# A change to a kernel

A Trainium2 kernel in raw Bass. Each change is traced through the code before it is run; then its result is given, and at the end why.

## The inputs

The reference program's inputs, by name, type and shape:

~~~text
L0_attn_x: float32 [8, 2048, 512]
L0_attn_Wa: float32 [512, 512]
L0_attn_Wx: float32 [512, 512]
L0_attn_ba: float32 [512]
L0_attn_bx: float32 [512]
L0_attn_Lam: float32 [512]
L0_ffn_Wq: float32 [512, 512]
L0_ffn_routers: float32 [255, 512]
L0_ffn_leaf_keys: float32 [256, 512]
L0_ffn_leaf_values: float32 [256, 512]
L0_ffn_Wout_w: float32 [512, 512]
L0_ffn_Wout_b: float32 [512]
~~~

## The kernel

This version passes the check below. Parts that the changes do not touch are left out, as marked.

~~~python
import numpy as np
import concourse.bass as bass
from concourse import mybir
from contextlib import ExitStack
def macaron_kernel(
    nc: bass.Bass,
    x_in: bass.AP,
    w_a: bass.AP,
    w_x: bass.AP,
    b_a: bass.AP,
    b_x: bass.AP,
    lam: bass.AP,
# ... lines 13 to 18 left out
):
    fp32, fp16, i32, u32 = mybir.dt.float32, mybir.dt.float16, mybir.dt.int32, mybir.dt.uint32
# ... lines 21 to 24 left out
    P = 128
    B, T, D = x_in.shape
    NODES = routers.shape[0]
    LEAVES = leaf_values.shape[0]
    HALF = LEAVES // 2
    DEPTH = LEAVES.bit_length() - 1
    KD = D // P
    KL = LEAVES // P
    GT = 512
    TILES = GT // P
    GROUPS = B * T // GT
    PER_SEQ = T // GT
    BANKS = 8
    SQ = 32
    QUADS = P // SQ
    MOVED = 16 * QUADS * QUADS
    UNROLL = 4
    D_LAST, P_LAST, LAST_G = GROUPS - 3, GROUPS - 2, GROUPS - 1
# ... lines 43 to 47 left out
    XN = 2.0 ** 8
    ROOT = 2.0 ** 7
    HIDDEN_SCALE = ROOT * 2.0 ** (DEPTH - 1)
# ... lines 51 to 61 stand in the diff
    out_g = out.rearrange("b t d -> (b t) d").rearrange("(g t p) d -> g p t d", t=TILES, p=P)
    ctx = ExitStack()
    with ctx:
        def sb(name, shape, dt=fp32):
            return ctx.enter_context(nc.sbuf_tensor(name, shape, dt))
        def sem(name):
            return ctx.enter_context(nc.semaphore(name))
        bank = [ctx.enter_context(nc.psum_tensor(f"bank{i}", [P, 512], fp32)) for i in range(BANKS)]
        x_rows = [sb(f"x_rows{i}", [P, TILES, D]) for i in range(2)]
        res = [sb(f"res{i}", [P, TILES, D]) for i in range(UNROLL)]
# ... lines 72 to 84 stand in the diff
        leaf1h, leaf1l = sb("leaf1h", [P, KL, GT], fp16), sb("leaf1l", [P, KL, GT], fp16)
        leaf3h, leaf3l = sb("leaf3h", [P, KL, GT], fp16), sb("leaf3l", [P, KL, GT], fp16)
        tanh_r = [sb(f"tanh_r{i}", [P, GT]) for i in range(2)]
        tanh_i = [sb(f"tanh_i{i}", [P, GT]) for i in range(2)]
        decay = sb("decay", [P, KD, GT])
        root = sb("root", [P, KD, GT])
        state = sb("state", [P, KD, GT])
        carry = sb("carry", [P, KD])
        wah, wal = sb("wah", [P, KD, D], fp16), sb("wal", [P, KD, D], fp16)
        wxh, wxl = sb("wxh", [P, KD, D], fp16), sb("wxl", [P, KD, D], fp16)
# ... lines 95 to 106 left out
        sign_row, one = sb("sign_row", [1, P]), sb("one", [1, 1])
# ... lines 108 to 121 left out
        loaded_routers, loaded_wq, loaded_leaves, loaded_wout, loaded_bias, loaded_gates, loaded_cols = map(
            sem, ("loaded_routers", "loaded_wq", "loaded_leaves", "loaded_wout", "loaded_bias",
                  "loaded_gate_weights", "loaded_columns"))
        loaded_x = [sem("loaded_x0"), sem("loaded_x1")]
        stored = [sem(f"stored{i}") for i in range(UNROLL)]
        constants, differences, setup_dve = map(sem, ("constants", "leaf_differences", "setup_dve"))
        sign_made, sign_read, routers_moved = map(sem, ("sign_made", "sign_read", "routers_moved"))
        lam_done, leaves_moved, wout_moved = map(sem, ("lam_done", "leaves_moved", "wout_moved"))
        setup_pe = sem("setup_pe")
        PE_SIGN, PE_ROUTERS, PE_W1, PE_LEAVES, PE_WOUT0, PE_WOUT1, PE_W2 = range(1, 8)
        peaked, peak_known, scale_known, w_hi, w_lo = map(sem, (
            "peaked", "peak_known", "scale_known", "w_hi", "w_lo"))
        W1_PEAK, GATES_PEAK, W2_PEAK = 1, 2, 3
# ... lines 135 to 141 stand in the diff
        r_out, i_out, y_t = map(sem, ("r_preact", "i_preact", "y_transposed"))
        n1_hi, n2_hi, n3_hi = map(sem, ("n1_hi", "n2_hi", "n3_hi"))
        tanh1, tanh3 = map(sem, ("gates1", "gates3"))
        leaf1_hi, leaf3_hi = map(sem, ("leaf1_hi", "leaf3_hi"))
# ... lines 146 to 153 stand in the diff
        moment = [sem(f"moment{n}") for n in (1, 2, 3)]
# ... lines 155 to 162 stand in the diff
        RELEASES = [None] * (N3_T + KD)
# ... lines 164 to 173 stand in the diff
        def by_token(cols, k):
            return cols[:, :, k, :].rearrange("p q (t j) -> p t q j", t=TILES)
        def split_view(columns):
            return columns.rearrange("p (t q j) -> p t q j", q=QUADS, t=TILES)
        block = ctx.enter_context(nc.Block())
        def wait(eng, semaphore, per_group, g, k):
            if isinstance(g, int) and (g < 0 or per_group * g + k <= 0):
                return
            eng.wait_ge(semaphore, per_group * g + k)
# ... lines 183 to 195 left out
        def _(sp):
            sp.dma_start(routers_s[:, 0, :], routers[0:P, :]).then_inc(loaded_routers, 16)
            sp.dma_start(routers_s[0:NODES - P, 1, :], routers[P:NODES, :]).then_inc(loaded_routers, 16)
            sp.dma_start(x_rows[0][:, :, :], x_g[0, :, :, :]).then_inc(loaded_x[0], 16)
# ... lines 200 to 212 stand in the diff
            def store(g, slot):
                for h in range(2):
# ... lines 215 to 232 stand in the diff
                sp.wait_ge(stored[slot], 32 * (GROUPS // UNROLL))
        @block.gpsimd
        def _(pool):
# ... lines 236 to 238 left out
            nc.gpsimd.affine_select(out=ident[:, :], in_=ident[:, :], compare_op=ALU.not_equal, fill=1.0,
                                    base=0, pattern=[[-1, P]], channel_multiplier=1).then_inc(constants, 1)
            pool.wait_ge(loaded_leaves, 32)
            nc.gpsimd.tensor_tensor(odd_s, odd_s, even_s, ALU.subtract).then_inc(differences, 1)
            def normalise(n, rows, g, into, free):
                mv = moments[n]
                wait(pool, moment[n], TILES, g, TILES)
                wait(pool, normed[n], TILES, g, 0)
                pass_waits(pool)
                nc.gpsimd.tensor_scalar(var_eps[n][:, :], mv[:, :, 1], XN ** -2, EPS * XN ** -2,
                                        ALU.mult, ALU.add).then_inc(row_scale[n], 1)
                nc.gpsimd.tensor_scalar(neg_mean[n][:, :], mv[:, :, 0], -1.0, 0.0,
                                        ALU.mult, ALU.add).then_inc(row_scale[n], 1)
# ... lines 252 to 255 left out
                wait(pool, free, KD, g, 0)
                pass_waits(pool)
                for t in range(TILES):
                    nc.gpsimd.tensor_scalar(into[:, t, :], rows[:, t, :], neg_mean[n][:, t:t + 1],
                                            rstd[n][:, t:t + 1], ALU.add, ALU.mult).then_inc(normed[n], 1)
            def overall_peak(count, cols):
                pool.wait_ge(peaked, count)
# ... lines 263 to 275 stand in the diff
            overall_peak(W1_PEAK, W1_COL)
            overall_peak(GATES_PEAK, GATE_COLS)
            columns1_lo(0)
            overall_peak(W2_PEAK, W2_COL)
            def step(s, m, b, c, d, n):
# ... lines 281 to 297 stand in the diff
        @block.scalar
        def _(act):
            act.dma_start(wq_s[:, :, :], w_q.rearrange("(k p) d -> p k d", p=P)).then_inc(loaded_wq, 16)
# ... lines 301 to 310 left out
            for j in range(2):
                nc.scalar.activation(leaves_t[:, 2 * j:2 * j + 2, :].rearrange("p k n -> p (k n)"),
                                     bank[4 + j][:, :], ACT.Copy).then_inc(leaves_moved, 1)
            for k in range(KD):
                act.wait_ge(setup_pe, (PE_WOUT0, PE_WOUT1)[k // 2])
                nc.scalar.activation(wout_t[:, k, :], bank[2 + k][:, :], ACT.Copy).then_inc(wout_moved, 1)
# ... lines 317 to 322 left out
            def weights_hi(ready, parts):
                act.wait_ge(scale_known, ready)
# ... lines 325 to 329 left out
            def split_hi(src_sem, per, base, g, k, hi, hi_sem):
                wait(act, src_sem, per, g, k + 1)
                nc.scalar.activation(hi, bank[(base + k) % BANKS][:, :], ACT.Copy).then_inc(hi_sem, 1)
            def r_gate(g, c):
                wait(act, r_out, KD, g, c + 1)
                wait(act, decayed, KD, g, c - 1)
                nc.scalar.activation(tanh_r[c % 2][:, :], bank[R_BANK[c]][:, :], ACT.Tanh,
                                     bias=ba_half[:, c:c + 1],
                                     scale=act_scale[:, W_A:W_A + 1]).then_inc(r_tanh, 1)
            def r_decay(g, c):
                wait(act, r_tanh, KD, g, c + 1)
                wait(act, scanned, KD, g - 1, c + 1)
                nc.scalar.activation(decay[:, c, :], tanh_r[c % 2][:, :], ACT.Exp,
                                     bias=log_a[:, c:c + 1], scale=-0.5 * LOG_C).then_inc(decayed, 1)
            def r_root(g, c):
                wait(act, decayed, KD, g, c + 1)
                wait(act, scaled, KD, g - 1, c + 1)
                nc.scalar.activation(root[:, c, :], decay[:, c, :], ACT.Square).then_inc(squared, 1)
                wait(act, squared, KD, g, c + 1)
                nc.scalar.activation(root[:, c, :], root[:, c, :], ACT.Relu, scale=-ROOT_SCALE,
                                     bias=root_bias[:, :]).then_inc(rest, 1)
# ... lines 351 to 357 stand in the diff
                wait(act, logits, 2, g, j + 1)
                wait(act, tree, TREE, g, 0)
                nc.scalar.activation(gates[:, 2 * j:2 * j + 2, :].rearrange("p t n -> p (t n)"),
# ... lines 361 to 379 stand in the diff
            def gates_and_decay(g, c):
                r_gate(g, c)
                i_gate(g, c)
                r_decay(g, c)
                r_root(g, c)
# ... lines 385 to 390 stand in the diff
                head = isinstance(s, int) and s == 0
                if head:
# ... lines 393 to 449 stand in the diff
        def _(dve):
            done = [0]
            def link(ins):
# ... lines 453 to 466 left out
            nc.vector.tensor_copy(sign[:, :], bank[7][:, 0:1]).then_inc(sign_read, 1)
            nc.vector.memset(routers_t[:, :, NODES:LEAVES], 0.0).then_inc(routers_moved, 1)
            dve.wait_ge(setup_pe, PE_ROUTERS)
            for k in range(KD):
                nc.vector.tensor_copy(routers_t[:, k, 0:NODES], bank[k][:, 0:NODES]).then_inc(routers_moved, 1)
            def split_lo(hi_sem, per, base, g, k, hi, lo, lo_sem):
                wait(dve, hi_sem, per, g, k + 1)
                nc.vector.tensor_tensor(lo, bank[(base + k) % BANKS][:, :], hi, ALU.subtract)\
                  .then_inc(lo_sem, 1)
            def row_stats(n, g, t, rows):
                nc.vector.bn_stats(stats[n][:, t, :], rows[:, t, :]).then_inc(stat[n], 1)
            def row_moments(n, g):
                wait(dve, normed[n], TILES, g, 0)
# ... lines 480 to 483 left out
            def add_and_stats(n, g, base, ffn, added, rows_in, rows, scale):
                for t in range(TILES):
                    wait(dve, ffn, TILES, g, t + 1)
                    src = bank[(base + t) % BANKS][:, :]
                    if scale is None:
                        nc.vector.tensor_tensor(rows[:, t, :], src, rows_in[:, t, :], ALU.add).then_inc(added, 1)
                    else:
                        nc.vector.scalar_tensor_tensor(rows[:, t, :], src, scale, rows_in[:, t, :],
                                                       ALU.mult, ALU.add).then_inc(added, 1)
                    if t:
                        wait(dve, added, TILES, g, t)
                        row_stats(n, g, t - 1, rows)
                wait(dve, added, TILES, g, TILES)
                row_stats(n, g, TILES - 1, rows)
                row_moments(n, g)
            def tree(g, gates, probs, leaf, tanhs, tree_sem, leaf_t):
                wait(dve, tanhs, 2, g, 2)
                count = 0
                for level in range(DEPTH - 1):
# ... lines 503 to 506 left out
                    if level == DEPTH - 2:
                        wait(dve, leaf_t, KL, g, 0)
# ... lines 509 to 512 left out
                    for side, sign_of in ((1, 1.0), (0, -1.0)):
# ... lines 514 to 516 left out
                        else:
                            nc.vector.scalar_tensor_tensor(under[:, :, :, side], t, sign_of,
                                                           probs[:, :, n:2 * n], ALU.add, ALU.mult)\
                              .then_inc(tree_sem, 1)
                        count += 1
                wait(dve, tree_sem, TREE, g, count)
                nc.vector.scalar_tensor_tensor(leaf[:, :, HALF:LEAVES], gates[:, :, HALF - 1:NODES], 1.0,
# ... lines 524 to 539 stand in the diff
                for c in range(KD):
                    wait(dve, scaled, KD, g, c + 1)
                    nc.vector.tensor_tensor_scan(state[:, c, :], decay[:, c, :], state[:, c, :],
                                                 0.0 if first else carry[:, c:c + 1],
                                                 ALU.mult, ALU.add).then_inc(scanned, 1)
                wait(dve, scanned, KD, g, KD)
                nc.vector.tensor_copy(carry[:, :], state[:, :, GT - 1]).then_inc(carried, 1)
            def finish(g, rows):
                for t in range(TILES):
                    wait(dve, ffn3, TILES, g, t + 1)
                    nc.vector.scalar_tensor_tensor(rows[:, t, :], bank[(Y3 + t) % BANKS][:, :],
                                                   ffn_scale[:, :], rows[:, t, :],
                                                   ALU.mult, ALU.add).then_inc(added3, 1)
            def input_stats(g, parity):
                if isinstance(g, int):
                    dve.wait_ge(loaded_x[parity], 16 * (g // 2 + 1))
                else:
                    dve.wait_ge(loaded_x[parity], 8 * (g - parity) + 16)
# ... lines 558 to 577 stand in the diff
            nc.vector.tensor_scalar(bx_half[:, :], bx_half[:, :], 0.5, None, ALU.mult)
            def set_scale(peak_count, cols):
                dve.wait_ge(peak_known, peak_count)
                link(nc.vector.tensor_scalar(peak_all[:, cols], peak_all[:, cols], 2.0 ** -96, 2.0 ** 96,
# ... lines 582 to 591 left out
            def weights_lo(ready, parts):
                dve.wait_ge(w_hi, ready)
# ... lines 594 to 596 left out
                last.then_inc(w_lo, 1)
# ... lines 598 to 612 left out
            def combine_w2():
# ... lines 614 to 622 left out
                link(nc.vector.tensor_scalar(ffn_scale[:, :], w_inv[:, W2_COL],
                                             0.5 / (2.0 * HIDDEN_SCALE), None, ALU.mult))
                set_scale(GATES_PEAK, GATE_COLS)
            def decay_bias():
                dve.wait_ge(lam_done, 3)
# ... lines 628 to 637 stand in the diff
                head = isinstance(s, int) and s == 0
                if head:
# ... lines 640 to 690 stand in the diff
                scale_input(LAST_G, c)
            scan(LAST_G, LAST_G % PER_SEQ == 0)
            finish(D_LAST, rows_d)
            add_and_stats(2, LAST_G, Y_T, y_t, added2, rows_l, rows_l, None)
            tree(P_LAST, gate3, prob3, leaf3, tanh3, tree3, leaf3_t)
            wait(dve, logits3, 2, LAST_G, 0)
            for k in range(KD):
# ... lines 698 to 704 stand in the diff
            finish(LAST_G, rows_l)
        @block.tensor
        def _(pe):
# ... lines 708 to 712 left out
            for k in range(KD):
                ch = slice(k * P, k * P + P)
# ... lines 715 to 728 left out
            for k in range(KD):
                ch, at_ = slice(k * P, k * P + P), k % 2 * LEAVES
# ... lines 731 to 758 left out
            def by_chunk(semaphore, chunks, g, first=True):
                def ready(k):
# ... lines 761 to 763 left out
            def transposes_to_channels(g, base, rows, ready, done_sem, free):
                for k in range(KD):
                    free(k)
                    if k == 0:
                        wait(pe, ready, TILES, g, TILES)
                    for t in range(TILES):
                        last = nc.tensor.transpose(bank[(base + k) % BANKS][:, t * P:t * P + P],
                                                   rows[:, t, k * P:k * P + P], ident[:, :])
                    last.then_inc(done_sem, 1)
            def tree_logits(g, base, nh, nl, hi, lo, done_sem, free):
                for j in range(2):
# ... lines 775 to 782 left out
                    last.then_inc(done_sem, 1)
            def leaf_transposes(g, base, leaf, tree_sem, done_sem, free):
                for k in range(KL):
                    free(k)
                    wait(pe, tree_sem, TREE, g, TREE - 1 + k)
                    for t in range(TILES):
                        last = nc.tensor.transpose(bank[(base + k) % BANKS][:, t * P:t * P + P],
                                                   leaf[:, t, k * P:k * P + P], ident[:, :])
                    last.then_inc(done_sem, 1)
            def ffn_out(g, base, lh, ll, hi, lo, done_sem, free):
                for t in range(TILES):
                    free(t)
                    tok = slice(t * P, t * P + P)
                    products(bank[(base + t) % BANKS][:, :],
                             [(lh[:, k, tok], w[:, k, :]) for k in range(KL) for w in (w2h, w2l)],
                             [(ll[:, k, tok], w2h[:, k, :]) for k in range(KL)],
# ... lines 799 to 807 stand in the diff
                    if before:
                        wait(pe, before[0], before[1], before[2], before[3] + 1)
                    return
                before = job - BANKS
                while RELEASES[before % JOBS] is None:
                    before -= BANKS
                lag, release, per, k = RELEASES[before % JOBS]
# ... lines 815 to 835 stand in the diff
                for t in range(TILES):
                    free(s, Y_T + t)
                    if t == 0:
                        wait(pe, scanned, KD, g, KD)
                    for c in range(KD):
                        last = nc.tensor.transpose(bank[(Y_T + t) % BANKS][:, c * P:c * P + P],
                                                   state[:, c, t * P:t * P + P], ident[:, :])
# ... lines 843 to 907 stand in the diff
def kernel(**inputs):
    import concourse.bacc as bacc
# ... lines 910 to 921 left out
~~~

## The check

Each version is built for the chip and then run in the instruction-level simulator with its race detector on. The run must end, and the outputs must be finite and agree with the reference within bounds. A version can fail by a data race, a semaphore race, a deadlock, NaN or inf, wrong values, a read of memory that it has not written, or a refusal by the build. The simulator fills memory that was never written with NaN and refuses most reads of bytes that still belong to an earlier tile. The race detector takes semaphore waits and drains, with what follows from them, as order. Queue order serves between TensorE's matmuls and transposes, except in the row-tile case below; on another engine it does not order a compute instruction's write after an earlier compute instruction's read, whatever the distance. It also counts as data races, when nothing orders them, two engines on one PSUM bank and 32-partition quadrant, reads included; two matmuls from different row tiles of one tiling mode into one bank and quadrant; and two Pool instructions in which different Q7 cores both read or both write the same 16 partitions, the cores being counted from each operand's start partition. A wait on an engine's compute instruction covers its earlier compute instructions. Most reads of SBUF or PSUM bytes last written under another tensor's name are refused, padding included.

## Change 1, to the kernel above

~~~diff
--- before.py
+++ after.py
@@ -51,11 +51,10 @@
     TOP = 14
     EXPONENT = 0x7F800000
     ROOT_SCALE = (0.5 / XN) ** 2
-    LOGITS1, Y_T, LEAF1_T, LOGITS3, Y1, LEAF3_T, Y3, N2_T = 0, 4, 18, 20, 22, 27, 32, 36
-    R_JOB, I_JOB = [2, 10, 17, 26], [8, 11, 16, 29]
-    JOBS = 40
-    N3_T = 44
-    LEAF3_T_LATE = 26
+    LOGITS1, Y_T, LOGITS3, LEAF1_T, Y1, LEAF3_T, Y3 = 0, 2, 6, 8, 14, 24, 28
+    R_JOB, I_JOB = [10, 12, 18, 20], [11, 13, 19, 21]
+    JOBS = 32
+    N3_T = 36
     R_BANK, I_BANK = ([j % BANKS for j in jobs] for jobs in (R_JOB, I_JOB))
     assert JOBS % BANKS == 0
     x_g = x_in.rearrange("b t d -> (b t) d").rearrange("(g t p) d -> g p t d", t=TILES, p=P)
@@ -72,13 +71,12 @@
         norm1 = sb("norm1", [P, TILES, D])
         norm2 = sb("norm2", [P, TILES, D])
         norm3 = sb("norm3", [P, TILES, D])
-        squares = sb("squares", [P, QUADS, KD, TILES * SQ])
+        squares, squares_b = (sb(n, [P, QUADS, KD, TILES * SQ]) for n in ("squares", "squares_b"))
+        cols2 = sb("cols2", [P, QUADS, KD, TILES * SQ])
         cols1, cols3 = (n[:, :, :].rearrange("p q (k n) -> p q k n", k=KD) for n in (norm1, norm3))
         n1h, n1l = sb("n1h", [P, KD, GT], fp16), sb("n1l", [P, KD, GT], fp16)
         n3h, n3l = sb("n3h", [P, KD, GT], fp16), sb("n3l", [P, KD, GT], fp16)
-        n2h = [sb(f"n2h{i}", [P, KD, GT], fp16) for i in range(2)]
-        n2l = [sb(f"n2l{i}", [P, KD, GT], fp16) for i in range(2)]
-        n2f = sb("n2f", [P, KD, GT])
+        n2h, n2l = sb("n2h", [P, KD, GT], fp16), sb("n2l", [P, KD, GT], fp16)
         gate1, gate3 = sb("gate1", [P, TILES, LEAVES]), sb("gate3", [P, TILES, LEAVES])
         prob1, prob3 = sb("prob1", [P, TILES, HALF]), sb("prob3", [P, TILES, HALF])
         leaf1, leaf3 = sb("leaf1", [P, TILES, LEAVES]), sb("leaf3", [P, TILES, LEAVES])
@@ -135,7 +133,7 @@
         W1_READY, W2_READY, GATES_READY = 1, 2, 3
         GATE_COLS, W1_COL, W2_COL = slice(W_A, W_X + 1), slice(W_1, W_1 + 1), slice(W_2, W_2 + 1)
         passed = sem("waits_passed")
-        n2_t, n3_t = map(sem, ("n2_transposed", "n3_transposed"))
+        n3_t = sem("n3_transposed")
         logits1, logits3 = map(sem, ("logits1", "logits3"))
         leaf1_t, leaf3_t = map(sem, ("leaf1_transposed", "leaf3_transposed"))
         ffn1, ffn3 = map(sem, ("ffn1_out", "ffn3_out"))
@@ -146,8 +144,7 @@
         r_tanh, i_tanh, decayed, squared, rest = map(sem, (
             "r_tanh", "i_tanh", "decayed", "squared", "one_minus_square"))
         rooted = sem("rooted")
-        n2_lo = sem("n2_lo")
-        squared_up, squared_up3 = map(sem, ("squares_transposed", "squares3_transposed"))
+        squared_up1, squared_up2, squared_up3 = (sem(f"squares{n}_transposed") for n in (1, 2, 3))
         leaf1_lo, leaf3_lo = map(sem, ("leaf1_lo", "leaf3_lo"))
         added1, added2, added3 = map(sem, ("added1", "added2", "added3"))
         stat = [sem(f"stat{n}") for n in (1, 2, 3)]
@@ -155,8 +152,8 @@
         tree1, tree3 = sem("tree1"), sem("tree3")
         gated, scaled, scanned = map(sem, ("gated", "scaled", "scanned"))
         carried = sem("carried")
-        moved, moved3 = map(sem, ("squares_moved", "squares3_moved"))
-        n1_lo, n3_lo = map(sem, ("n1_lo", "n3_lo"))
+        moved1, moved2, moved3 = (sem(f"squares{n}_moved") for n in (1, 2, 3))
+        n1_lo, n2_lo, n3_lo = map(sem, ("n1_lo", "n2_lo", "n3_lo"))
         row_scale = [sem(f"row_scale{n}") for n in (1, 2, 3)]
         normed = [sem(f"normed{n}") for n in (1, 2, 3)]
         TREE = 2 * (DEPTH - 1) + 1
@@ -164,10 +161,10 @@
         for lag, jobs, release in (
                 (1, R_JOB, r_tanh), (1, I_JOB, i_tanh),
                 (2, range(Y_T, Y_T + TILES), added2), (0, range(LOGITS1, LOGITS1 + 2), tanh1),
-                (2, range(N3_T, N3_T + KD), n3_lo), (0, range(LEAF1_T, LEAF1_T + KL), leaf1_lo),
+                (0, range(LEAF1_T, LEAF1_T + KL), leaf1_lo),
                 (3, range(LOGITS3, LOGITS3 + 2), tanh3), (0, range(Y1, Y1 + TILES), added1),
                 (3, range(LEAF3_T, LEAF3_T + KL), leaf3_lo), (3, range(Y3, Y3 + TILES), added3),
-                (0, range(N2_T, N2_T + KD), n2_lo)):
+                (2, range(N3_T, N3_T + KD), n3_lo)):
             for k, job in enumerate(jobs):
                 assert RELEASES[job] is None
                 RELEASES[job] = (lag, release, len(jobs), k)
@@ -200,13 +197,15 @@
             sp.dma_start(wout_s[:, :, :], w_out.rearrange("(k p) d -> p k d", p=P)).then_inc(loaded_wout, 16)
             sp.dma_start(wx_s[:, :, :], w_x.rearrange("(k p) h -> p k h", p=P)).then_inc(loaded_gates, 16)
             sp.dma_start(x_rows[1][:, :, :], x_g[1, :, :, :]).then_inc(loaded_x[1], 16)
-            def move_squares(g, made, split, cols, done_sem):
+            def move_squares(g, made, source, split, cols, done_sem):
                 wait(sp, made, TILES, g, TILES)
                 wait(sp, split, KD, g, 0)
+                if cols is cols2:
+                    wait(sp, scaled, KD, g, 0)
                 for q in range(QUADS):
                     for r in range(QUADS):
                         sp.dma_start(cols[r * SQ:(r + 1) * SQ, q, :, :],
-                                     squares[q * SQ:(q + 1) * SQ, r, :, :]).then_inc(done_sem, 16)
+                                     source[q * SQ:(q + 1) * SQ, r, :, :]).then_inc(done_sem, 16)
             def load(g, parity):
                 wait(sp, added1, TILES, g - 2, TILES)
                 sp.dma_start(x_rows[parity][:, :, :], x_g[g, :, :, :]).then_inc(loaded_x[parity], 16)
@@ -215,18 +214,23 @@
                     wait(sp, added3, TILES, g, 2 * h + 2)
                     sp.dma_start(out_g[g, :, 2 * h:2 * h + 2, :], res[slot][:, 2 * h:2 * h + 2, :])\
                       .then_inc(stored[slot], 16)
-            move_squares(0, squared_up, n1_lo, cols1, moved)
+            def move1(g):
+                move_squares(g, squared_up1, squares, n1_lo, cols1, moved1)
+            def move3(g):
+                move_squares(g, squared_up3, squares, n3_lo, cols3, moved3)
+            move1(0)
             def step(s, m, b, c, d, n):
                 if n:
-                    move_squares(s + 1, squared_up, n1_lo, cols1, moved)
+                    move1(s + 1)
+                if c:
+                    move3(s - 2)
                 if not isinstance(s, int) or s + 2 < GROUPS:
                     load(s + 2, m % 2)
-                if c:
-                    move_squares(s - 2, squared_up3, n3_lo, cols3, moved3)
+                move_squares(s, squared_up2, squares_b, n2_lo, cols2, moved2)
                 if d:
                     store(s - 3, (m - 3) % UNROLL)
             steps(sp, step)
-            move_squares(P_LAST, squared_up3, n3_lo, cols3, moved3)
+            move3(P_LAST)
             for g in (D_LAST, P_LAST, LAST_G):
                 store(g, g % UNROLL)
             for slot in range(UNROLL):
@@ -263,13 +267,18 @@
                 nc.gpsimd.partition_all_reduce(peak_all[:, cols], peak[:, cols], P, RMAX)\
                   .then_inc(peak_known, 1)
             def columns_lo(g, logits, hi_sem, cols, hi, lo, lo_sem):
-                wait(pool, logits, 2, g, 0)
+                if cols is cols2:
+                    wait(pool, i_out, KD, g, 0)
+                else:
+                    wait(pool, logits, 2, g, 0)
                 for k in range(KD):
                     wait(pool, hi_sem, KD, g, k + 1)
                     nc.gpsimd.tensor_tensor(split_view(lo[:, k, :]), by_token(cols, k),
                                             split_view(hi[:, k, :]), ALU.subtract).then_inc(lo_sem, 1)
             def columns1_lo(g):
                 columns_lo(g, logits1, n1_hi, cols1, n1h, n1l, n1_lo)
+            def columns2_lo(g):
+                columns_lo(g, None, n2_hi, cols2, n2h, n2l, n2_lo)
             def columns3_lo(g):
                 columns_lo(g, logits3, n3_hi, cols3, n3h, n3l, n3_lo)
             normalise(0, x_rows[0], 0, norm1, n1_lo)
@@ -281,17 +290,19 @@
                 head = isinstance(s, int) and s == 0
                 if n:
                     normalise(0, x_rows[(m + 1) % 2], s + 1, norm1, n1_lo)
-                if d:
-                    columns3_lo(s - 3)
+                if b:
+                    columns2_lo(s - 1)
                 if c:
                     normalise(2, res[(m - 2) % UNROLL], s - 2, norm3, n3_lo)
                 if n and not head:
                     columns1_lo(s + 1)
-                normalise(1, res[m], s, norm2, n2_t)
+                normalise(1, res[m], s, norm2, squared_up2)
                 if head:
                     columns1_lo(s + 1)
+                if c:
+                    columns3_lo(s - 2)
             steps(pool, step)
-            columns3_lo(D_LAST)
+            columns2_lo(LAST_G)
             normalise(2, res[P_LAST % UNROLL], P_LAST, norm3, n3_lo)
             columns3_lo(P_LAST)
             normalise(2, res[LAST_G % UNROLL], LAST_G, norm3, n3_lo)
@@ -351,7 +362,8 @@
             def i_gate(g, c):
                 wait(act, i_out, KD, g, c + 1)
                 wait(act, gated, KD, g, c - 1)
-                nc.scalar.activation(tanh_i[c % 2][:, :], bank[I_BANK[c]][:, :], ACT.Tanh,
+                nc.scalar.activation(tanh_i[c % 2][:, :].rearrange("p (q t j) -> p t q j", q=QUADS, t=TILES),
+                                     split_view(bank[I_BANK[c]][:, :]), ACT.Tanh,
                                      bias=bx_half[:, c:c + 1],
                                      scale=act_scale[:, W_X:W_X + 1]).then_inc(i_tanh, 1)
             def tree_gates(g, j, logits, base, gates, tanhs, tree):
@@ -361,19 +373,24 @@
                                      bank[(base + j) % BANKS][:, :], ACT.Tanh,
                                      scale=act_scale[:, W_1:W_1 + 1]).then_inc(tanhs, 1)
             def columns_hi(g, logits, moved_sem, cols, hi, hi_sem):
-                wait(act, logits, 2, g, 0)
+                if cols is cols2:
+                    wait(act, i_out, KD, g, 0)
+                else:
+                    wait(act, logits, 2, g, 0)
                 wait(act, moved_sem, MOVED, g, MOVED)
                 for k in range(KD):
                     nc.scalar.activation(split_view(hi[:, k, :]), by_token(cols, k), ACT.Copy)\
                       .then_inc(hi_sem, 1)
             def columns1_hi(g):
-                columns_hi(g, logits1, moved, cols1, n1h, n1_hi)
+                columns_hi(g, logits1, moved1, cols1, n1h, n1_hi)
+            def columns2_hi(g):
+                columns_hi(g, None, moved2, cols2, n2h, n2_hi)
             def columns3_hi(g):
                 columns_hi(g, logits3, moved3, cols3, n3h, n3_hi)
-            def leaves3_hi(g, base=LEAF3_T):
+            def leaves3_hi(g):
                 wait(act, ffn3, TILES, g, 0)
                 for k in range(KL):
-                    split_hi(leaf3_t, KL, base, g, k, leaf3h[:, k, :], leaf3_hi)
+                    split_hi(leaf3_t, KL, LEAF3_T, g, k, leaf3h[:, k, :], leaf3_hi)
             def gates3(g):
                 for j in range(2):
                     tree_gates(g, j, logits3, LOGITS3, gate3, tanh3, tree3)
@@ -385,6 +402,12 @@
             def take_roots(g):
                 wait(act, rest, KD, g, KD)
                 nc.scalar.activation(root[:, :, :], root[:, :, :], ACT.Sqrt).then_inc(rooted, 1)
+            def last_gates(g):
+                r_gate(g, 3)
+                r_decay(g, 3)
+                r_root(g, 3)
+                i_gate(g, 3)
+                take_roots(g)
             columns1_hi(0)
             def step(s, m, b, c, d, n):
                 ga, gb, gc, gd = s, s - 1, s - 2, s - 3
@@ -393,57 +416,41 @@
                     weights_hi(W2_READY, [(w2h[:, :, :], w2_s, W_2)])
                 for j in range(2):
                     tree_gates(ga, j, logits1, LOGITS1, gate1, tanh1, tree1)
-                if b:
-                    gates_and_decay(gb, 0)
-                if d:
-                    columns3_hi(gd)
+                wait(act, ffn1, TILES, ga, 0)
+                for k in range(KL):
+                    split_hi(leaf1_t, KL, LEAF1_T, ga, k, leaf1h[:, k, :], leaf1_hi)
                 if head:
                     weights_hi(GATES_READY, [(wah[:, :, :], wa_s[:, :, :], W_A),
                                              (wxh[:, :, :], wx_s[:, :, :], W_X)])
+                if d:
+                    gates3(gd)
+                if b:
+                    columns2_hi(gb)
+                    gates_and_decay(gb, 0)
+                if n:
+                    columns1_hi(ga + 1)
                 if b:
                     gates_and_decay(gb, 1)
                     gates_and_decay(gb, 2)
-                wait(act, ffn1, TILES, ga, 0)
-                for k in range(KL):
-                    split_hi(leaf1_t, KL, LEAF1_T, ga, k, leaf1h[:, k, :], leaf1_hi)
-                if d:
-                    gates3(gd)
-                if n:
-                    columns1_hi(ga + 1)
-                if b:
-                    r_gate(gb, 3)
-                    r_decay(gb, 3)
                 if d:
                     leaves3_hi(gd)
                 if b:
-                    r_root(gb, 3)
-                    i_gate(gb, 3)
-                    take_roots(gb)
-                wait(act, gated, KD, gb, KD)
-                wait(act, i_out, KD, ga - 2, KD)
-                for k in range(KD):
-                    wait(act, n2_t, KD, ga, k + 1)
-                    nc.scalar.activation(n2f[:, k, :], bank[(N2_T + k) % BANKS][:, :], ACT.Copy)
-                    nc.scalar.activation(n2h[m % 2][:, k, :], bank[(N2_T + k) % BANKS][:, :],
-                                         ACT.Copy).then_inc(n2_hi, 1)
+                    last_gates(gb)
+                if c:
+                    columns3_hi(gc)
             steps(act, step)
-            gates_and_decay(LAST_G, 0)
-            columns3_hi(D_LAST)
-            gates_and_decay(LAST_G, 1)
+            columns2_hi(LAST_G)
             gates3(D_LAST)
-            gates_and_decay(LAST_G, 2)
-            r_gate(LAST_G, 3)
-            r_decay(LAST_G, 3)
+            for c in range(KD - 1):
+                gates_and_decay(LAST_G, c)
             leaves3_hi(D_LAST)
-            r_root(LAST_G, 3)
-            i_gate(LAST_G, 3)
-            take_roots(LAST_G)
+            last_gates(LAST_G)
             columns3_hi(P_LAST)
             gates3(P_LAST)
             wait(act, logits3, 2, LAST_G, 0)
             for k in range(KD):
                 split_hi(n3_t, KD, N3_T, 0, k, n3h[:, k, :], n3_hi)
-            leaves3_hi(P_LAST, LEAF3_T_LATE)
+            leaves3_hi(P_LAST)
             gates3(LAST_G)
             leaves3_hi(LAST_G)
         @block.vector
@@ -524,16 +531,16 @@
                                                leaf[:, :, 0:HALF], ALU.add, ALU.mult).then_inc(tree_sem, 1)
             def gate_input(g, c):
                 wait(dve, i_tanh, KD, g, c + 1)
-                if c == 0:
-                    wait(dve, y_t, TILES, g, 0)
-                nc.vector.scalar_tensor_tensor(state[:, c, :], tanh_i[c % 2][:, :], 1.0, n2f[:, c, :],
-                                               ALU.add, ALU.mult).then_inc(gated, 1)
+                nc.vector.scalar_tensor_tensor(
+                    cols2[:, :, c, :], tanh_i[c % 2][:, :].rearrange("p (q n) -> p q n", q=QUADS), 1.0,
+                    cols2[:, :, c, :], ALU.add, ALU.mult).then_inc(gated, 1)
             def scale_input(g, c):
                 if c == 0:
                     wait(dve, rooted, 1, g, 1)
+                    wait(dve, y_t, TILES, g, 0)
                 wait(dve, gated, KD, g, c + 1)
-                nc.vector.tensor_tensor(state[:, c, :], state[:, c, :], root[:, c, :], ALU.mult)\
-                  .then_inc(scaled, 1)
+                nc.vector.tensor_tensor(split_view(state[:, c, :]), by_token(cols2, c),
+                                        split_view(root[:, c, :]), ALU.mult).then_inc(scaled, 1)
             def scan(g, first):
                 if not first:
                     wait(dve, carried, 1, g, 0)
@@ -558,20 +565,20 @@
                 for t in range(TILES):
                     row_stats(0, g, t, x_rows[parity])
                 row_moments(0, g)
-            def transpose_squares(g, ready, rows, made, last_sem, last_g):
+            def transpose_squares(g, ready, rows, into, made, last_sem, last_g):
                 for t in range(TILES):
                     wait(dve, ready, TILES, g, t + 1)
                     if t == 0:
                         wait(dve, last_sem, MOVED, last_g, MOVED)
                     nc.vector.transpose(
-                        squares[:, :, :, t * SQ:(t + 1) * SQ].rearrange("p r k j -> p k r j").bitcast(u32),
+                        into[:, :, :, t * SQ:(t + 1) * SQ].rearrange("p r k j -> p k r j").bitcast(u32),
                         rows[:, t, :].rearrange("p (k r j) -> p k r j", r=QUADS, j=SQ).bitcast(u32))\
                       .then_inc(made, 1)
             def squares1(g):
-                before = (moved, g - 1) if isinstance(g, int) and g < 4 else (moved3, g - 4)
-                transpose_squares(g, normed[0], norm1, squared_up, *before)
+                before = (moved1, g - 1) if isinstance(g, int) and g < 4 else (moved3, g - 4)
+                transpose_squares(g, normed[0], norm1, squares, squared_up1, *before)
             def squares3(g, before):
-                transpose_squares(g, normed[2], norm3, squared_up3, *before)
+                transpose_squares(g, normed[2], norm3, squares, squared_up3, *before)
             input_stats(0, 0)
             dve.wait_ge(loaded_cols, 48)
             nc.vector.tensor_scalar(ba_half[:, :], ba_half[:, :], 0.5, None, ALU.mult)
@@ -628,10 +635,10 @@
                 link(nc.vector.scalar_tensor_tensor(log_a[:, :], lam_col[:, :], 0.0, lam_ln[:, :],
                                                     ALU.min, ALU.subtract))
                 link(nc.vector.tensor_scalar(log_a[:, :], log_a[:, :], -0.5 * LOG_C, None, ALU.add))
-            def leaves3_lo(g, base=LEAF3_T):
+            def leaves3_lo(g):
                 wait(dve, ffn3, TILES, g, 0)
                 for k in range(KL):
-                    split_lo(leaf3_hi, KL, base, g, k, leaf3h[:, k, :], leaf3l[:, k, :], leaf3_lo)
+                    split_lo(leaf3_hi, KL, LEAF3_T, g, k, leaf3h[:, k, :], leaf3l[:, k, :], leaf3_lo)
             def step(s, m, b, c, d, n):
                 ga, gb, gc, gd = s, s - 1, s - 2, s - 3
                 rows_a, rows_c, rows_d = (res[(m - lag) % UNROLL] for lag in (0, 2, 3))
@@ -640,51 +647,50 @@
                     combine_w2()
                 if n:
                     input_stats(s + 1, (m + 1) % 2)
-                if c:
-                    add_and_stats(2, gc, Y_T, y_t, added2, rows_c, rows_c, None)
                 tree(ga, gate1, prob1, leaf1, tanh1, tree1, leaf1_t)
                 if head:
                     weights_lo(W2_READY, [(w2l[:, :, :], w2_s, w2h[:, :, :], W_2)])
-                if n:
+                if n and not head:
                     squares1(s + 1)
-                if b:
-                    gate_input(gb, 0)
-                    gate_input(gb, 1)
-                if b:
-                    gate_input(gb, 2)
                 wait(dve, ffn1, TILES, ga, 0)
                 for k in range(KL):
                     split_lo(leaf1_hi, KL, LEAF1_T, ga, k, leaf1h[:, k, :], leaf1l[:, k, :], leaf1_lo)
+                if head:
+                    squares1(s + 1)
+                if c:
+                    add_and_stats(2, gc, Y_T, y_t, added2, rows_c, rows_c, None)
                 if d:
                     tree(gd, gate3, prob3, leaf3, tanh3, tree3, leaf3_t)
                 wait(dve, stored[m], 32 // UNROLL, s - m, 0)
                 add_and_stats(1, ga, Y1, ffn1, added1, x_rows[m % 2], rows_a, ffn_scale[:, :])
+                if c:
+                    squares3(gc, (moved1, ga + 1) if n else (moved3, gc - 1))
+                if b:
+                    gate_input(gb, 0)
+                    gate_input(gb, 1)
+                if d:
+                    leaves3_lo(gd)
+                if b:
+                    gate_input(gb, 2)
+                transpose_squares(ga, normed[1], norm2, squares_b, squared_up2, moved2, ga - 1)
                 if head:
                     weights_lo(GATES_READY, [(wal[:, :, :], wa_s[:, :, :], wah[:, :, :], W_A),
                                              (wxl[:, :, :], wx_s[:, :, :], wxh[:, :, :], W_X)])
                     decay_bias()
-                if d:
-                    leaves3_lo(gd)
-                if c:
-                    squares3(gc, (moved, ga + 1) if n else (moved3, gc - 1))
                 if b:
                     gate_input(gb, 3)
+                    for k in range(KD):
+                        scale_input(gb, k)
+                    scan(gb, (m - 1) % PER_SEQ == 0)
                 if d:
                     finish(gd, rows_d)
-                wait(dve, i_out, KD, ga - 2, KD)
-                for k in range(KD):
-                    if b:
-                        scale_input(gb, k)
-                    split_lo(n2_hi, KD, N2_T, ga, k, n2h[m % 2][:, k, :], n2l[m % 2][:, k, :], n2_lo)
-                if b:
-                    scan(gb, (m - 1) % PER_SEQ == 0)
             steps(dve, step)
             rows_d, rows_p, rows_l = (res[g % UNROLL] for g in (D_LAST, P_LAST, LAST_G))
             add_and_stats(2, P_LAST, Y_T, y_t, added2, rows_p, rows_p, None)
+            tree(D_LAST, gate3, prob3, leaf3, tanh3, tree3, leaf3_t)
+            squares3(P_LAST, (moved3, D_LAST))
             for c in range(KD - 1):
                 gate_input(LAST_G, c)
-            tree(D_LAST, gate3, prob3, leaf3, tanh3, tree3, leaf3_t)
-            squares3(P_LAST, (moved3, D_LAST))
             leaves3_lo(D_LAST)
             gate_input(LAST_G, KD - 1)
             for c in range(KD):
@@ -698,7 +704,7 @@
                 wait(dve, n3_hi, KD, LAST_G, k + 1)
                 nc.vector.tensor_tensor(n3l[:, k, :], bank[(N3_T + k) % BANKS][:, :], n3h[:, k, :],
                                         ALU.subtract).then_inc(n3_lo, 1)
-            leaves3_lo(P_LAST, LEAF3_T_LATE)
+            leaves3_lo(P_LAST)
             tree(LAST_G, gate3, prob3, leaf3, tanh3, tree3, leaf3_t)
             finish(P_LAST, rows_p)
             leaves3_lo(LAST_G)
@@ -799,9 +805,9 @@
                              by_chunk(lo, KL, g, t == 0),
                              by_chunk(hi, KL, g) if t == 0 else None).then_inc(done_sem, 1)
             user = {}
-            def free(s, job, place=None):
+            def free(s, job):
                 lag, release, per, k = RELEASES[job]
-                at_ = (place or job) % BANKS
+                at_ = job % BANKS
                 before = user.get(at_)
                 user[at_] = (release, per, s - lag, k)
                 if isinstance(s, int):
@@ -815,21 +821,20 @@
                 wait(pe, release, per, s - lag if before >= 0 else s - 1 - lag, k + 1)
             def first_logits(g, s):
                 tree_logits(g, LOGITS1, n1h, n1l, n1_hi, n1_lo, logits1, lambda j: free(s, LOGITS1 + j))
-            def r_gate(g, par, c, s):
-                gate(g, par, c, R_JOB, wah, wal, r_out, s)
-            def i_gate(g, par, c, s):
-                gate(g, par, c, I_JOB, wxh, wxl, i_out, s)
-            def gates(g, par, c, s):
-                r_gate(g, par, c, s)
-                i_gate(g, par, c, s)
-            def gate(g, par, c, jobs, wh, wl, done_sem, s):
+            def r_gate(g, c, s):
+                gate(g, c, R_JOB, wah, wal, r_out, s)
+            def i_gate(g, c, s):
+                gate(g, c, I_JOB, wxh, wxl, i_out, s)
+            def gates(g, c, s):
+                r_gate(g, c, s)
+                i_gate(g, c, s)
+            def gate(g, c, jobs, wh, wl, done_sem, s):
                 free(s, jobs[c])
                 ch = slice(c * P, c * P + P)
-                nh, nl = n2h[par], n2l[par]
                 first = done_sem is r_out and c == 0
                 products(bank[jobs[c] % BANKS][:, :],
-                         [(w[:, k, ch], nh[:, k, :]) for k in range(KD) for w in (wh, wl)],
-                         [(wh[:, k, ch], nl[:, k, :]) for k in range(KD)],
+                         [(w[:, k, ch], n2h[:, k, :]) for k in range(KD) for w in (wh, wl)],
+                         [(wh[:, k, ch], n2l[:, k, :]) for k in range(KD)],
                          by_chunk(n2_lo, KD, g, first), by_chunk(n2_hi, KD, g) if first else None)\
                     .then_inc(done_sem, 1)
             def y_transposes(g, s):
@@ -843,65 +848,51 @@
                     last.then_inc(y_t, 1)
             def logits_3(g, s):
                 tree_logits(g, LOGITS3, n3h, n3l, n3_hi, n3_lo, logits3, lambda j: free(s, LOGITS3 + j))
-            def leaves_3(g, base, s):
-                leaf_transposes(g, base, leaf3, tree3, leaf3_t,
-                                lambda k: free(s, LEAF3_T + k, base + k))
+            def leaves_3(g, s):
+                leaf_transposes(g, LEAF3_T, leaf3, tree3, leaf3_t, lambda k: free(s, LEAF3_T + k))
             def ffn_3(g, s):
                 ffn_out(g, Y3, leaf3h, leaf3l, leaf3_hi, leaf3_lo, ffn3, lambda t: free(s, Y3 + t))
             def step(s, m, b, c, d, n):
                 ga, gb, gc, gd = s, s - 1, s - 2, s - 3
-                par = (m - 1) % 2
                 head = isinstance(s, int) and s == 0
                 if head:
                     pe.wait_ge(w_lo, W1_READY)
                 first_logits(ga, s)
+                if c:
+                    y_transposes(gc, s)
+                if d:
+                    logits_3(gd, s)
+                leaf_transposes(ga, LEAF1_T, leaf1, tree1, leaf1_t, lambda k: free(s, LEAF1_T + k))
+                if head:
+                    pe.wait_ge(w_lo, W2_READY)
+                ffn_out(ga, Y1, leaf1h, leaf1l, leaf1_hi, leaf1_lo, ffn1, lambda t: free(s, Y1 + t))
                 if isinstance(s, int) and s == 1:
                     pe.wait_ge(w_lo, GATES_READY)
                 if b:
-                    r_gate(gb, par, 0, s)
-                if c:
-                    y_transposes(gc, s)
+                    for q in range(KD - 1):
+                        gates(gb, q, s)
+                if d:
+                    leaves_3(gd, s)
                 if b:
-                    i_gate(gb, par, 0, s)
-                if b:
-                    r_gate(gb, par, 1, s)
-                    i_gate(gb, par, 1, s)
-                    r_gate(gb, par, 2, s)
-                if b:
-                    i_gate(gb, par, 2, s)
-                leaf_transposes(ga, LEAF1_T, leaf1, tree1, leaf1_t, lambda k: free(s, LEAF1_T + k))
-                if d:
-                    logits_3(gd, s)
-                if head:
-                    pe.wait_ge(w_lo, W2_READY)
-                ffn_out(ga, Y1, leaf1h, leaf1l, leaf1_hi, leaf1_lo, ffn1, lambda t: free(s, Y1 + t))
-                if b:
-                    r_gate(gb, par, 3, s)
-                if d:
-                    leaves_3(gd, LEAF3_T, s)
-                if b:
-                    i_gate(gb, par, 3, s)
+                    gates(gb, KD - 1, s)
                 if d:
                     ffn_3(gd, s)
-                transposes_to_channels(ga, N2_T, norm2, normed[1], n2_t, lambda k: free(s, N2_T + k))
             steps(pe, step)
-            s_1, s_2, s_3, par = GROUPS, GROUPS + 1, GROUPS + 2, LAST_G % 2
-            gates(LAST_G, par, 0, s_1)
+            s_1, s_2, s_3 = GROUPS, GROUPS + 1, GROUPS + 2
             y_transposes(P_LAST, s_1)
-            gates(LAST_G, par, 1, s_1)
             logits_3(D_LAST, s_1)
-            gates(LAST_G, par, 2, s_1)
-            r_gate(LAST_G, par, 3, s_1)
-            leaves_3(D_LAST, LEAF3_T, s_1)
-            i_gate(LAST_G, par, 3, s_1)
+            for c in range(KD - 1):
+                gates(LAST_G, c, s_1)
+            leaves_3(D_LAST, s_1)
+            gates(LAST_G, KD - 1, s_1)
             ffn_3(D_LAST, s_1)
             y_transposes(LAST_G, s_2)
             logits_3(P_LAST, s_2)
             transposes_to_channels(LAST_G, N3_T, norm3, normed[2], n3_t, lambda k: free(s_2, N3_T + k))
-            leaves_3(P_LAST, LEAF3_T_LATE, s_2)
+            leaves_3(P_LAST, s_2)
             logits_3(LAST_G, s_3)
             ffn_3(P_LAST, s_2)
-            leaves_3(LAST_G, LEAF3_T, s_3)
+            leaves_3(LAST_G, s_3)
             ffn_3(LAST_G, s_3)
 _INS = ['L0_attn_x', 'L0_attn_Wa', 'L0_attn_Wx', 'L0_attn_ba', 'L0_attn_bx', 'L0_attn_Lam',
         'L0_ffn_Wq', 'L0_ffn_routers', 'L0_ffn_leaf_values', 'L0_ffn_Wout_w', 'L0_ffn_Wout_b']
~~~

### Trace

1. Hunks in order.
- Job table: LOGITS1 0-1, Y_T 2-5, LOGITS3 6-7, LEAF1_T 8-9, R 10,12,18,20, I 11,13,19,21, Y1 14-17, LEAF3_T 24-25, Y3 28-31, JOBS 32, N3_T 36.
- Buffers: adds `squares_b` and `cols2`; removes `n2f` and the second `n2h`/`n2l`.
- Semaphores: `n2_t` goes; `squared_up1`, `squared_up2`, `moved1` and `moved2` appear.
- RELEASES: the N2_T row goes and the N3_T row moves.
- SP: `move_squares` gains a source, and group s moves through `cols2`.
- Pool: `columns2_lo`, a new order, and norm2 freed by `squared_up2`.
- ACT: `tanh_i` in (q t j) layout, `columns2_hi`, a new order and tail.
- DVE: `gate_input` in place on `cols2`, `scale_input` into `state`, a second transposed-squares path, a new order and tail.
- PE: N2 transposes removed, gates on a single n2h/n2l, a new order, no LEAF3_T_LATE.

2. Space and names. `squares_b` and `cols2` add 8 KiB each per partition. `n2f` frees 8 KiB and two fp16 tiles free 4 KiB each, so the net is zero. The semaphore count grows by one. No printed line still uses a removed name.

3. Is the bank chain in PE issue order? Banks per step:
- 0 and 1: logits1, leaf1, Y1+2/+3, leaf3.
- 2 and 3: y, gates 0, gates 2.
- 4 and 5: y+2/+3, gates 1, gates 3, Y3.
- 6 and 7: logits3, Y1, Y3+2/+3.

Issue order is first_logits, y, logits_3, leaf1, ffn1, gates 0-2, leaves_3, gates 3, ffn_3, so jobs ascend on each bank. For symbolic s, job 2 gives -6, index 26 is None, then -14 gives 18: r_tanh of s-2. Job 6 gives -2, index 30: added3 of s-4. Job 30 passes 22 (None) to 14: added1 of s. Job 28 finds 20: r_tanh of s-1. All are the true previous users. Index 36-39 fits the list of 40, and no job repeats, so the assertion holds.

4. Who writes `cols2` before it is read? `move_squares(s, squared_up2, squares_b, ...)` issues 16 DMAs of +16, MOVED = 256. `columns2_hi` waits moved2 to 256(g+1), the full count. The pool waits `n2_hi`, so it is covered too. The Trainium skill's DMA page says only the full count means the data landed, and only full counts are waited for. Before overwriting, SP waits `n2_lo` at 4g and `scaled` at 4g, which cover the readers of g-1 and the in-place writes.

5. Can `gate_input` overwrite `cols2` while ACT or Pool still reads it? It writes `cols2[:, :, c, :]` after i_tanh 4g+c+1. i_tanh follows i_out, and PE issued r_gate 0 with `by_chunk(n2_lo, KD, g, first)` before it. The inside of `by_chunk` is left out, but `first` passes for r_out and c = 0, whose products read all four chunks of n2l. PE therefore passed every n2_lo, each after its n2_hi, before any i_out. The write is ordered.

6. Is the token layout consistent? The bank columns are (t q j); the ACT output view "p (q t j) -> p t q j" stores them as (q t j). `cols2[:, :, c, :]` is [P, q, t*j], matching "p (q n)". In `scale_input`, `by_token(cols2, c)` and both `split_view`s are [P, t, q, j], so `state` returns to token order for the scan. Scale stays XN, with the same ROOT_SCALE. Three free dimensions match the existing `columns_lo` operands. Both SBUF inputs start at partition 0.

7. Single n2h/n2l: ACT and Pool wait i_out at 4g, the last gate of g-1 on PE (i after r, c = 3). PE order carries the earlier reads. Closed by `wait(act, i_out, KD, g, 0)` and its pool twin.

8. `norm2` and `squares_b`. Pool waits squared_up2 at 4g, and DVE gives four per group. DVE waits normed[1] per tile and moved2 at 256g before rewriting `squares_b`. Does `add_and_stats(2, ...)` still write `res` after the pool's read? `transpose_squares` waits all four normed[1] first, which orders it.

9. Does `state` race with the old carry copy or y transposes? `scale_input` waits y_t at 4g at c = 0, so the transposes of g-1 are complete. The carry copy of g-1 reads `state` on DVE, and queue order does not serve. `wait(dve, gated, KD, g, c + 1)` waits for a later DVE instruction, so it covers that copy.

10. Shared `squares`. At s = 2, squares1(3) waits moved1(2), then squares3(0) waits moved1(3). At s = 3, squares1(4) waits moved3(0), the latest user. In the last step squares3(D_LAST) waits moved3(D_LAST-1), and in the tail P_LAST waits moved3(D_LAST). Each names the previous mover.

11. Deadlock, first step. Pool runs normalise0(1), then normalise1(0), then columns1_lo(1). DVE runs input_stats(1), tree, leaf1_lo, squares1(1), add_and_stats(1, 0), so both normalises have their moments. squared_up1 lets SP move group 1, and ACT reaches columns1_hi(1) after the gate weights, whose scale comes from `combine_w2`. GATES lo follows transpose_squares(0), and PE waits for it only at s = 1.

12. Deadlock, middle step. ACT leaf1_hi and gates3(s-3) need logits and tree1. columns2_hi(s-1) needs moved2(s-1), which needs scaled(s-2) from DVE step s-1. columns2_lo is Pool's second job, then PE gates 0 runs once added2(s-2) frees its banks. DVE squares3(s-2) needs normed[2] and moved1(s+1), both available. i_gate c = 2 needs gate_input 0; i_gate c = 3 needs gate_input 1, which precedes leaves3_lo. leaves3_lo needs ACT leaves3_hi, which follows only gates 2 and PE leaves_3. transpose_squares(s) needs normalise1(s), behind columns1_lo(s+1), which needs columns1_hi after gates 0. Gates 3 then completes, then rooted, scaling, scan and finish. SP reaches move2(s) after move1, move3 and load, all released earlier in DVE order. No cycle forms.

13. Tail. N3_T uses banks 4-7: 4 and 5 are freed by added2(LAST_G), 6 and 7 by tanh3(P_LAST). leaves_3(P_LAST) uses 0 and 1 after leaf3_lo(D_LAST). logits_3(LAST_G) waits n3_lo of LAST_G on 6 and 7. ffn_3(P_LAST) waits tanh3(LAST_G) there; ACT issues gates3(LAST_G) after leaves3_hi(P_LAST), and its tree3 count is met by DVE's earlier tree(P_LAST). leaves_3(LAST_G) and ffn_3(LAST_G) follow leaf3_lo(P_LAST) and added3(P_LAST). columns3_lo and columns3_hi of D_LAST already ran in the final step. Pool's four n3_lo for P_LAST precede DVE's, through normed[2](LAST_G), so no wait is met by the wrong increment.

14. Setup banks. The setup's PE lines are partly left out. New first users of 2-5 appear only at s = 1, behind W2_READY and GATES_READY, and LEAF1_T now takes banks logits1 already holds. Nothing printed opens a conflict.

15. Weighing: no fault was found. The riskiest new access is the in-place write of `cols2` by `gate_input`, closed by PE passing n2_lo before any i_out and by `wait(dve, i_tanh, KD, g, c + 1)`. What remains open is in left-out helpers such as `steps` and `by_chunk`. The forecast is a pass.

Verdict before the run: it passes the check (chance of passing: 86 in 100).

### Result

The version passed the check.

## Why change 1 passed

A near version was refused by the build:

~~~text
AssertionError: scalar_tensor_tensor: in1 lowers to [[2048, 128], [32, 4], [512, 4], [1, 32]], which has 3 free dimensions of more than one element; the compiler back end takes at most two besides the partition dimension (contiguous dimensions merge: slice or rearrange the operand so that they do, or issue one scalar_tensor_tensor per outer index) (the compiler back end: "ScalarTensorTensor instruction requires 2D or 3D inputs")
  line 186, in steps: at(s)
  line 184, in at: emit(s, s % UNROLL, 1 <= s, 2 <= s, 3 <= s, s + 1 < GROUPS)
  line 669, in step: gate_input(gb, 0)
[cut]
~~~

From that version to this one (the hunks that bear on the fault; 2 others are left out):

~~~diff
--- before.py
+++ after.py
@@ -202,5 +202,5 @@
                 wait(sp, split, KD, g, 0)
                 if cols is cols2:
-                    wait(sp, gated, KD, g, 0)
+                    wait(sp, scaled, KD, g, 0)
                 for q in range(QUADS):
                     for r in range(QUADS):
@@ -363,5 +363,6 @@
                 wait(act, i_out, KD, g, c + 1)
                 wait(act, gated, KD, g, c - 1)
-                nc.scalar.activation(tanh_i[c % 2][:, :], bank[I_BANK[c]][:, :], ACT.Tanh,
+                nc.scalar.activation(tanh_i[c % 2][:, :].rearrange("p (q t j) -> p t q j", q=QUADS, t=TILES),
+                                     split_view(bank[I_BANK[c]][:, :]), ACT.Tanh,
                                      bias=bx_half[:, c:c + 1],
                                      scale=act_scale[:, W_X:W_X + 1]).then_inc(i_tanh, 1)
@@ -532,14 +532,14 @@
             def gate_input(g, c):
                 wait(dve, i_tanh, KD, g, c + 1)
-                if c == 0:
-                    wait(dve, y_t, TILES, g, 0)
-                nc.vector.scalar_tensor_tensor(split_view(state[:, c, :]), split_view(tanh_i[c % 2][:, :]), 1.0,
-                                               by_token(cols2, c), ALU.add, ALU.mult).then_inc(gated, 1)
+                nc.vector.scalar_tensor_tensor(
+                    cols2[:, :, c, :], tanh_i[c % 2][:, :].rearrange("p (q n) -> p q n", q=QUADS), 1.0,
+                    cols2[:, :, c, :], ALU.add, ALU.mult).then_inc(gated, 1)
             def scale_input(g, c):
                 if c == 0:
                     wait(dve, rooted, 1, g, 1)
+                    wait(dve, y_t, TILES, g, 0)
                 wait(dve, gated, KD, g, c + 1)
-                nc.vector.tensor_tensor(state[:, c, :], state[:, c, :], root[:, c, :], ALU.mult)\
-                  .then_inc(scaled, 1)
+                nc.vector.tensor_tensor(split_view(state[:, c, :]), by_token(cols2, c),
+                                        split_view(root[:, c, :]), ALU.mult).then_inc(scaled, 1)
             def scan(g, first):
                 if not first:
~~~

The most exposed place is `gate_input`, a `scalar_tensor_tensor`. The message states the rule: at most two free dimensions of more than one element besides the partition.

The near version gave it `by_token(cols2, c)` as in1, lowered to `[32, 4], [512, 4], [1, 32]`, which is three. This version passes `cols2[:, :, c, :]` as in1 and out. By the shape of `cols2` that is [512, 4], [1, 128], which is two. `tanh_i` is viewed as "p (q n) -> p q n", a contiguous run.

The reordering moved to instructions that passed with three free dimensions: the `activation` in `i_gate`, which writes (q t j), and the `tensor_tensor` in `scale_input`, which reads `by_token(cols2, c)` and writes `split_view(state[:, c, :])`.

Two waits follow the data. `scale_input` is now the last reader of `cols2`, so SP waits `scaled` instead of `gated`. It is also the first writer of `state`, so it takes the `y_t` wait. What either old wait would do here was not run.

The in-place write stays behind Pool's and ACT's reads because r_gate 0 is handed `n2_lo` through `by_chunk`, whose inside is left out.

On a chip. No chip run of this version is shown, and a pass in the simulator leaves that open.

The trace in hindsight. The forecast was right. Steps 4, 5, 6 and 9 decided it: full `moved2` counts, the in-place write, matching layouts, reuse of `state`. Step 6 wrote the shape as [P, q, t*j] but never tested it against the `scalar_tensor_tensor` limit, the one fault a run showed.

Step 12 is false twice. "follows only gates 2 and PE leaves_3": on ACT, `columns1_hi(ga + 1)` also stands earlier, and `leaves3_hi` waits `ffn3`. "all released earlier in DVE order": `move1` and `move3` also wait `n1_lo` and `n3_lo`, which Pool raises there. Both were met from earlier work, so no cycle forms.

Steps 5 and 14 rested on left-out lines, `by_chunk` and the PE setup. The result settles both for the simulator.

To carry over. When a layout change puts a strided view into `scalar_tensor_tensor`, count the free dimensions that remain after contiguous ones merge, at most two. When the reordering moves to another instruction, check that the waits on the buffers' last reader and first writer move with it.
